# A change to a kernel

A Trainium2 kernel in raw Bass. Each change is traced through the code before it is run; then its result is given, and at the end why.

## The inputs

From the reference program:

~~~python
kernel_name = 'mk_dlrm_tower_d1_rec_r8_f79c23'
~~~

The reference program's inputs, by name, type and shape:

~~~text
r_dense_features: float32 [2048, 128]
ids: int32 [2048, 26]
tbl_0: float32 [1000, 128]
tbl_1: float32 [12500, 128]
tbl_2: float32 [1000, 128]
tbl_3: float32 [125000, 128]
tbl_4: float32 [1250, 128]
tbl_5: float32 [1000, 128]
tbl_6: float32 [12500, 128]
tbl_7: float32 [12500, 128]
tbl_8: float32 [1000, 128]
tbl_9: float32 [1250, 128]
tbl_10: float32 [1250, 128]
tbl_11: float32 [1000, 128]
tbl_12: float32 [1000, 128]
tbl_13: float32 [1250, 128]
tbl_14: float32 [12500, 128]
tbl_15: float32 [1000, 128]
tbl_16: float32 [12500, 128]
tbl_17: float32 [1000, 128]
tbl_18: float32 [12500, 128]
tbl_19: float32 [12500, 128]
tbl_20: float32 [1000, 128]
tbl_21: float32 [1000, 128]
tbl_22: float32 [1250, 128]
tbl_23: float32 [1000, 128]
tbl_24: float32 [1250, 128]
tbl_25: float32 [1000, 128]
W_top1: float32 [607, 512]
b_top1: float32 [512]
W_top2: float32 [512, 256]
b_top2: float32 [256]
W_top3: float32 [256, 1]
~~~

## The kernel

This version passes the check below. Lines that stand in the diff are not repeated here, as marked.

~~~python
import numpy as np
import concourse.bass as bass
from concourse import mybir
from contextlib import ExitStack
BATCH, DIM, TABLES = 2048, 128, 26
VOCAB = [1000, 12500, 1000, 125000, 1250, 1000, 12500, 12500, 1000, 1250, 1250, 1000, 1000, 1250,
         12500, 1000, 12500, 1000, 12500, 12500, 1000, 1000, 1250, 1000, 1250, 1000]
FEATURES = TABLES + 1
PAIRS = FEATURES * (FEATURES - 1) // 2
HIDDEN1, HIDDEN2 = 512, 256
BLOCK_LOOKUPS = [11] * 4
LOOKUPS, FEWEST = max(BLOCK_LOOKUPS), min(BLOCK_LOOKUPS)
LOOKED_UP = [t for t in range(TABLES) if VOCAB[t] == 1000][:LOOKUPS]
ORDER = [t + 1 for t in LOOKED_UP] + [t + 1 for t in range(TABLES) if t not in LOOKED_UP] + [0]
GATHERED = [f - 1 for f in ORDER[FEWEST:-1]]
SIDE = FEATURES - 1
BAND = 5
BLOCK = 512
def pair_list():
    pairs = []
    for r0 in range(0, SIDE - 1, BAND):
        pairs += [(r, s) for r in range(r0, r0 + BAND) for s in range(r0 + BAND - 1, SIDE)]
    pairs.append((SIDE - 1, SIDE - 1))
    for i in range(BAND - 1):
        pairs += [(r0 + i, s) for r0 in range(0, SIDE - 1, BAND) for s in range(r0 + i, r0 + BAND - 1)]
    return pairs
def pair_rows():
    rows = []
    for r, s in pair_list():
        a, b = sorted((ORDER[r], ORDER[s + 1]))
        rows.append(DIM + a * FEATURES - a * (a + 1) // 2 + (b - a - 1))
    assert len(set(rows)) == PAIRS
    return rows
def dlrm_tower(nc, dense, ids_gathered, ids_looked_up, tables, w1_dense, w1_pairs, b1, w2, b2, w3, out):
    fp32, fp32r = mybir.dt.float32, mybir.dt.float32r
    i32, i16, u32 = mybir.dt.int32, mybir.dt.int16, mybir.dt.uint32
    ALU, ACT = mybir.AluOpType, mybir.ActivationFunctionType
    TILE = 128
    TILES = BATCH // TILE
    BLOCKS = BATCH // BLOCK
    IN_BLOCK = BLOCK // TILE
    def grouped(features):
        n = -(-len(features) // 4)
        return [features[len(features) * e // n:len(features) * (e + 1) // n] for e in range(n)]
# ... lines 45 to 62 stand in the diff
        timed.append((time, len(timed), step))
    FIRST, LENGTH, GROUP_TIME = 98.0, 94.0, 5.0
    def begins(b):
        return 3.0 if b == 0 else 3.0 + FIRST + LENGTH * (b - 1)
    def ends(b):
        return begins(b) + (FIRST if b == 0 else LENGTH)
    def look_time(k, h):
# ... lines 70 to 76 stand in the diff
    for i in range(LOOKUPS):
        at(-20 + i, "load", i)
        at(-8 + 0.1 * i if i < 2 else look_time(i - 2, 1) - 0.1, "high", i)
        at(-7 + 0.1 * i if i < 2 else look_time(i - 2, 1) + 0.1, "low", i)
# ... lines 81 to 90 stand in the diff
        at(look_time(k, 1) + 0.01, "look_out", k)
    for t in range(TILES):
        for e in range(len(GROUP[t])):
            at(embed_time(t, e), "embed", t, e)
        before = GROUP_NO[t, len(GROUP[t]) - 1] - ROW_SLOTS
        at(embed_time(*GROUP_USES[before]) + 0.1 if before >= 0 else -3, "drow", t)
    for b in range(BLOCKS):
        first = b * IN_BLOCK
        last_rows = embed_time(first + IN_BLOCK - 1, len(GROUP[first]) - 1)
        at(last_rows - 3.0, "gram", first)
        at(last_rows + 0.4, "turn", first)
        at(last_rows + 0.5, "gram", first + 1)
        at(last_rows + 4.4, "gram", first + 2)
        at(last_rows + 4.5, "turn", first + 1)
        at(last_rows + 4.6, "pairs", first)
        at(last_rows + 8.5, "gram", first + 3)
        at(last_rows + 8.6, "turn", first + 2)
        at(last_rows + 8.7, "pairs", first + 1)
        at(last_rows + 12.7, "turn", first + 3)
        at(last_rows + 12.8, "pairs", first + 2)
        at(last_rows + 16.9, "pairs", first + 3)
# ... lines 112 to 126 stand in the diff
    last_step, through = [None] * EMB_BANKS, list(range(-EMB_BANKS, 0))
    for now, s in enumerate(STEPS):
        if s[0] in ("embed", "z") or (s[0] == "look" and s[2] == 0):
            i = through.index(min(through))
            emb_bank_of[s], emb_before[s] = i, last_step[i]
            last_step[i] = s
            through[i] = STEP_NO["look_out", s[1]] if s[0] == "look" else now
    placed = {s: i + 1 for i, s in enumerate(s for s in STEPS if s[0] in ("embed", "look_out"))}
    for b in range(1, BLOCKS):
        t = b * IN_BLOCK
        assert STEP_NO["l1", b - 1, 3] < STEP_NO["embed", t, len(GROUP[t]) - 1]
    ctx = ExitStack()
    with ctx:
        def sb(name, shape, dt=fp32):
            return ctx.enter_context(nc.sbuf_tensor(name, shape, dt))
        def sem(name):
            return ctx.enter_context(nc.semaphore(name))
        ident = sb("ident", [128, 128])
# ... lines 145 to 174 stand in the diff
        b2_sb = sb("b2_sb", [128, N2])
        row_number = sb("row_number", [128, CHUNKS])
        row_number_i = sb("row_number_i", [128, CHUNKS], i32)
        y_rows = sb("y_rows", [1, BLOCK])
        mix_ps, emb_ps = (ctx.enter_context(nc.psum_tensor(name, [128, 512 * GRAM_BANKS], fp32))
                          for name in ("mix_ps", "emb_ps"))
        gram_ps = [mix_ps, emb_ps]
        first_ids_in, ids_in = sem("first_ids_in"), sem("ids_in")
        rows_in = [sem(f"rows_in{s}") for s in range(ROW_SLOTS)]
        dense_in = [sem(f"dense_in{s}") for s in range(2)]
        raw_in = [sem(f"raw_in{i}") for i in range(LOOKUPS)]
        lids_in = [sem(f"lids_in{s}") for s in range(LIDS)]
        weights_in = sem("weights_in")
        y_out = sem("y_out")
        zeroed, const_ready = sem("zeroed"), sem("const_ready")
        hot_used = sem("hot_used")
# ... lines 191 to 216 stand in the diff
                engine.wait_ge(semaphore, count)
        def run(parts):
            for what, *n in STEPS:
                if what in parts:
                    parts[what](*n)
        def emb_bank(use):
            i = emb_bank_of[use]
            return emb_ps[:, 512 * i:512 * i + 512]
        def layer_bank(n):
            return mix_ps[:, 512 * n:512 * n + 512]
        def odd_before(step):
            return max([t + 1 for t in range(1, TILES, 2) if STEP_NO["gram", t] < STEP_NO[step]], default=0)
        def wait_emb_bank(engine, use):
            before = emb_before[use]
            if before is None or odd_before(before) < odd_before(use):
                wait(engine, turn_done, odd_before(use))
# ... lines 233 to 249 stand in the diff
                sp.dma_start(raw[:, i, 1, :], tables[LOOKED_UP[i]].rearrange("(p c) d -> p (c d)", c=CHUNKS)) \
                    .then_inc(raw_in[i], 16)
                if i == 2:
                    sp.dma_start(gather_ids[:, 1:TILES, :], ids_gathered[:, 1:TILES, :]).then_inc(ids_in, 16)
            def load_lids(k):
                wait(sp, hot_ready, CHUNKS * (k - LIDS + 1))
                b, i = LOOKS[k]
                sp.dma_start(lids[:, k % LIDS, :],
                             ids_looked_up[i:i + 1, b * BLOCK:(b + 1) * BLOCK].to_broadcast([128, BLOCK])) \
                    .then_inc(lids_in[k % LIDS], 16)
            def drow(t):
                use = GROUP_NO[t, len(GROUP[t]) - 1]
                wait(sp, embeds_done, use - ROW_SLOTS + 1)
# ... lines 263 to 275 stand in the diff
            sp.dma_start(gather_ids[:, 0, :], ids_gathered[:, 0, :]).then_inc(first_ids_in, 16)
            run({"load": load, "lids": load_lids, "drow": drow, "weights_load": weights_load})
        @block.gpsimd
        def _(pool):
            pool.memset(ident[:, :], 0.0).then_inc(zeroed, 1)
            pool.iota(row_number_i[:, :], pattern=[[1, CHUNKS]], base=0, channel_multiplier=CHUNKS) \
                .then_inc(zeroed, 1)
            pool.wait_ge(zeroed, 2)
            pool.affine_select(out=ident[:, :], in_=ident[:, :], compare_op=ALU.not_equal, fill=1.0,
                               base=0, pattern=[[-1, 128]], channel_multiplier=1).then_inc(const_ready, 1)
            pool.tensor_copy(row_number[:, :], row_number_i[:, :]).then_inc(const_ready, 1)
            pool.wait_ge(first_ids_in, 16)
            for t in range(TILES):
                if t == 1:
                    pool.wait_ge(ids_in, 16)
                if t % IN_BLOCK == 0:
                    wait(pool, grams_done, t)
                for e, group in enumerate(GROUP[t]):
                    use = GROUP_NO[t, e]
                    wait(pool, embeds_done, use - ROW_SLOTS + 1)
                    for q, f in enumerate(group):
                        if f < FEATURES - 1:
                            g = f - FEWEST
                            pool.indirect_dma_start(
                                out=rows[:, use % ROW_SLOTS, q, :], out_offset=None, in_=tables[GATHERED[g]],
                                in_offset=bass.IndirectOffsetOnAxis(ap=gather_ids[:, t, g:g + 1], axis=0),
                            ).then_inc(rows_in[use % ROW_SLOTS], 16)
        def rows_landed(use):
            return 16 * sum(len([f for f in GROUP[t][e] if f < FEATURES - 1])
                            for t, e in GROUP_USES[use % ROW_SLOTS:use + 1:ROW_SLOTS])
        @block.tensor
        def _(pe):
            def look(k, h):
                use, i = ("look", k, 0), LOOKS[k][1]
                bank = emb_bank(use)
                if h == 0:
                    wait_emb_bank(pe, use)
                    if k < LOOKUPS:
                        pe.wait_ge(table_low, k + 1)
                for c in range(h * CHUNKS // 2, (h + 1) * CHUNKS // 2):
                    n = k * CHUNKS + c
                    pe.wait_ge(hot_ready, n + 1)
                    cols = slice(DIM * c, DIM * c + DIM)
                    pe.matmul(bank[:, :], table_hl[:, i, 0, cols], hot[:, n % HOTS, :], start=(c == 0), stop=False)
                    pe.matmul(bank[:, :], table_hl[:, i, 1, cols], hot[:, n % HOTS, :],
                              start=False, stop=(c == CHUNKS - 1)).then_inc(hot_used, 1)
            def embed(t, e):
                use, n = ("embed", t, e), GROUP_NO[t, e]
                pe.wait_ge(rows_in[n % ROW_SLOTS], rows_landed(n))
                if e == len(GROUP[t]) - 1:
                    pe.wait_ge(dense_in[t % 2], 16 * (t // 2 + 1))
                wait_emb_bank(pe, use)
                for q in range(len(GROUP[t][e])):
                    last = pe.transpose(emb_bank(use)[:, 128 * q:128 * q + 128], rows[:, n % ROW_SLOTS, q, :], ident[:, :])
                last.then_inc(embeds_done, 1)
            def gram(t):
                b = t // IN_BLOCK
                pe.wait_ge(emb_placed, max(
                    [placed["look_out", k] for k in range(len(LOOKS)) if LOOKS[k][0] == b] +
                    [placed["embed", t, e] for e in range(len(GROUP[t]))]))
                wait(pe, turn_done, t - 1)
                if t % IN_BLOCK == 0 and b > 0:
                    pe.wait_ge(y_ready, b)
# ... lines 339 to 345 stand in the diff
                        col = 512 * (q // IN_BANK) + 2 * SIDE * (q % IN_BANK)
                        last = pe.matmul(gram_ps[t % 2][64 * g:64 * g + 64, col:col + 2 * SIDE],
                                         emb[:, at_pair + 1:at_pair + 65],
                                         bass.AP(emb, at_pair, [[EMB_WIDE, 128], [SECOND, 2], [1, SIDE]]),
                                         start=True, stop=True)
                last.then_inc(grams_done, 1)
            def z(b, c):
                use = ("z", b, c)
                if c == 0:
                    pe.wait_ge(pairs_done, (b + 1) * IN_BLOCK)
                wait_emb_bank(pe, use)
                for t in range(IN_BLOCK):
                    last = pe.transpose(emb_bank(use)[0:KCH[c], TILE * t:TILE * t + TILE],
                                        pairs[:, t, 128 * c:128 * c + KCH[c]], ident[:, :])
# ... lines 360 to 396 stand in the diff
                    last = pe.matmul(layer_bank(2)[0:1, :], w3_sb[:, m:m + 1], h2[:, m, :], start=(m == 0), stop=(m == N2 - 1))
                last.then_inc(l3_full, 1)
            pe.wait_ge(const_ready, 2)
            pe.wait_ge(gaps_zeroed, 2)
            for _ in range(WARM_UP):
                pe.matmul(mix_ps[:, 0:128], ident[:, :], ident[:, :], start=True, stop=True)
            run({"look": look, "embed": embed, "gram": gram, "z": z, "l1": l1, "l2": l2, "l3": l3})
        @block.scalar
        def _(act):
            def high(i):
                act.wait_ge(raw_in[i], 16)
                act.activation(table_hl[:, i, 0, :], raw[:, i, 1, :], ACT.Copy).then_inc(table_high, 1)
            def look_out(k):
                b, i = LOOKS[k]
                act.wait_ge(hot_used, CHUNKS * (k + 1))
                bank = emb_bank(("look", k, 0))
                act.activation(bass.AP(emb, i, [[EMB_WIDE, 128], [PAIR_WIDE, BLOCK // 2], [SECOND, 2]]),
                               bank.rearrange("p (u e) -> p u e", e=2), ACT.Copy).then_inc(emb_placed, 1)
            def embed(t, e):
                use = ("embed", t, e)
# ... lines 417 to 466 stand in the diff
                wait(act, y_out, 16 * b)
                act.activation(y_rows[:, :].rearrange("p (g q e) -> p g q e", q=32, e=2),
                               layer_bank(2)[0:1, :].rearrange("p (g e q) -> p g q e", e=2, q=32),
# ... lines 470 to 486 stand in the diff
            def low(i):
                dve.wait_ge(table_high, i + 1)
                dve.tensor_tensor(table_hl[:, i, 1, :], raw[:, i, 1, :], table_hl[:, i, 0, :].bitcast(fp32),
                                  ALU.subtract).then_inc(table_low, 1)
# ... lines 491 to 552 stand in the diff
    ids = np.asarray(inputs["ids"])
    w1 = np.asarray(inputs["W_top1"])
    low_ids = np.ascontiguousarray(ids[:, LOOKED_UP].T).view(np.int16)[:, 0::2]
    arrays = {
        "dense": np.ascontiguousarray(inputs["r_dense_features"]),
        "ids_gathered": np.ascontiguousarray(ids[:, GATHERED].reshape(-1, 128, len(GATHERED)).transpose(1, 0, 2)),
        "ids_looked_up": np.ascontiguousarray(low_ids),
        "w1_dense": np.ascontiguousarray(np.concatenate([w1[:DIM], w1[DIM + PAIRS:]])),
        "w1_pairs": np.ascontiguousarray(w1[pair_rows()]),
        "b1": np.ascontiguousarray(np.asarray(inputs["b_top1"]).reshape(-1, 128).T),
        "w2": np.ascontiguousarray(inputs["W_top2"]),
        "b2": np.ascontiguousarray(np.asarray(inputs["b_top2"]).reshape(-1, 128).T),
        "w3": np.ascontiguousarray(np.asarray(inputs["W_top3"]).reshape(-1, 128).T),
    }
    for t in range(TABLES):
        table = np.asarray(inputs[f"tbl_{t}"])
        fill = 1024 - VOCAB[t] if t in LOOKED_UP else 0
        arrays[f"table{t}"] = np.ascontiguousarray(np.pad(table, ((0, fill), (0, 0))))
    nc = bacc.Bacc("TRN2", target_bir_lowering=False, num_devices=1, dynamic_dma_scratch_size=4096)
    ap = {name: nc.dram_tensor(name, a.shape, mybir.dt.from_np(a.dtype), kind="ExternalInput").ap()
          for name, a in arrays.items()}
    out = nc.dram_tensor("y", (BATCH, 1), mybir.dt.float32, kind="ExternalOutput").ap()
    dlrm_tower(nc, ap["dense"], ap["ids_gathered"], ap["ids_looked_up"],
               [ap[f"table{t}"] for t in range(TABLES)], ap["w1_dense"], ap["w1_pairs"],
               ap["b1"], ap["w2"], ap["b2"], ap["w3"], out)
    return run_bass_kernel_spmd(nc, [arrays], core_ids=[0]).results[0]["y"]
~~~

## The check

Each version is built for the chip and then run in the instruction-level simulator with its race detector on. The run must end, and the outputs must be finite and agree with the reference within bounds. A version can fail by a data race, a semaphore race, a deadlock, NaN or inf, wrong values, a read of memory that it has not written, or a refusal by the build. The simulator fills memory that was never written with NaN and refuses most reads of bytes that still belong to an earlier tile.

## Change 1, to the kernel above

~~~diff
--- before.py
+++ after.py
@@ -45,18 +45,16 @@
     GROUP = [grouped(list(range(BLOCK_LOOKUPS[t // IN_BLOCK], FEATURES))) for t in range(TILES)]
     GROUP_USES = [(t, e) for t in range(TILES) for e in range(len(GROUP[t]))]
     GROUP_NO = {use: n for n, use in enumerate(GROUP_USES)}
-    ROW_SLOTS = 5
+    ROW_SLOTS = 8
     WARM_UP = 22
     CHUNKS = 8
     GRAM_BANKS, IN_BANK = 4, 8
     SECOND, PAIR_WIDE = 32, 59
     KCH = [128, 128, PAIRS - 256, DIM]
     N1, N2 = HIDDEN1 // 128, HIDDEN2 // 128
-    HOTS = 6
-    LIDS = 2
+    HOTS = 10
+    LIDS = 3
     EMB_BANKS = 4
-    Z_SLOTS = H1_SLOTS = 2
-    PAIR_SLOTS = 4
     LOOKS = [(b, i) for b in range(BLOCKS) for i in range(BLOCK_LOOKUPS[b])]
     timed = []
     def at(time, *step):
@@ -70,7 +68,7 @@
         b, i = LOOKS[k]
         if b == 0:
             return 9.0 + 5.3 * (i + h / 2)
-        return begins(b) + 9.6 + 5.6 * (i + h / 2)
+        return begins(b) + 4.8 + 5.8 * (i + h / 2)
     def embed_time(t, e):
         g = GROUP_NO[t, e] - GROUP_NO[t // IN_BLOCK * IN_BLOCK, 0]
         return begins(t // IN_BLOCK) + GROUP_TIME * (g + 1) + 2.9
@@ -81,10 +79,7 @@
     at(-5, "weights_load")
     for k in range(len(LOOKS)):
         at(look_time(k - LIDS, 1) + 2.0 if k >= LIDS else -30 + k, "lids", k)
-        if k and LOOKS[k][1] == 0:
-            at(begins(LOOKS[k][0]) + 7.0, "hots", k, 0)
-        else:
-            at(look_time(k - 1, 1) + 0.02 if k else -6.5, "hots", k, 0)
+        at(max(look_time(k - 1, 1) + 0.02, begins(LOOKS[k][0]) + 4.0) if k else -6.5, "hots", k, 0)
         at(look_time(k, 0) + 0.02 if k else -6.4, "hots", k, 1)
         for h in range(2):
             at(look_time(k, h), "look", k, h)
@@ -112,15 +107,14 @@
         after = ends(b)
         at(after + 0.1, "l1", b, 3)
         for c in range(3):
-            at(after + 6.5 + 0.1 * c, "z", b, c)
-            at(after + 8.5 + 3.0 * c, "l1", b, c)
+            at(after + 5.0 + 0.1 * c, "z", b, c)
+            at(after + 6.5 + 4.0 * c, "l1", b, c)
         for n in range(N1):
-            at(after + (15.0 + 0.7 * n if n < H1_SLOTS else 19.6 + 2.2 * (n - H1_SLOTS)), "h1", b, n)
-            at(after + 19.5 + 2.2 * n, "l2", b, n)
-        at(after + 27.5, "h2", b)
-        at(after + 28.5, "l3", b)
-    for j in range(6):
-        at(58 + 2 * j, "weights", j)
+            at(after + 16.0 + 1.0 * n, "h1", b, n)
+            at(after + 18.6 + 1.8 * n, "l2", b, n)
+        at(after + 25.5, "h2", b)
+        at(after + 27.0, "l3", b)
+    at(58, "weights")
     STEPS = [step for _, _, step in sorted(timed)]
     STEP_NO = {step: i for i, step in enumerate(STEPS)}
     emb_bank_of, emb_before = {}, {}
@@ -145,30 +139,22 @@
         EMB_WIDE = BLOCK // 2 * PAIR_WIDE + 8
         emb = sb("emb", [128, EMB_WIDE])
         room_at = nc.sbuf_base
-        room = sb("room", [128, 2 * (H1_SLOTS + Z_SLOTS) * BLOCK])
-        h1h = nc.alloc_sbuf_tensor_at("h1h", [128, H1_SLOTS, BLOCK], fp32r, offset=room_at)
-        h1l = nc.alloc_sbuf_tensor_at("h1l", [128, H1_SLOTS, BLOCK], fp32r, offset=room_at + H1_SLOTS * BLOCK * 4)
-        z_at = room_at + 2 * H1_SLOTS * BLOCK * 4
-        zh = nc.alloc_sbuf_tensor_at("zh", [128, Z_SLOTS, BLOCK], fp32r, offset=z_at)
-        zl = nc.alloc_sbuf_tensor_at("zl", [128, Z_SLOTS, BLOCK], fp32r, offset=z_at + Z_SLOTS * BLOCK * 4)
-        h2 = nc.alloc_sbuf_tensor_at("h2", [128, N2, BLOCK], fp32, offset=z_at)
-        w1_stage = nc.alloc_sbuf_tensor_at("w1_stage", [128, 5, HIDDEN1], fp32, offset=room_at)
-        w2_stage = nc.alloc_sbuf_tensor_at("w2_stage", [128, N1, HIDDEN2], fp32, offset=room_at + 5 * HIDDEN1 * 4)
+        room = sb("room", [128, 2 * SIDE * 32 + N1 * BLOCK])
+        turned = nc.alloc_sbuf_tensor_at("turned", [128, 2, SIDE, 32], fp32, offset=room_at)
+        z_x = nc.alloc_sbuf_tensor_at("z_x", [128, 3, BLOCK], fp32, offset=room_at)
+        h2 = nc.alloc_sbuf_tensor_at("h2", [128, N2, BLOCK], fp32, offset=room_at)
+        h1_at = room_at + 2 * SIDE * 32 * 4
+        pairs = nc.alloc_sbuf_tensor_at("pairs", [128, IN_BLOCK, PAIRS], fp32, offset=h1_at)
+        h1_x = nc.alloc_sbuf_tensor_at("h1_x", [128, N1, BLOCK], fp32, offset=h1_at)
+        w1_stage = nc.alloc_sbuf_tensor_at("w1_stage", [128, HIDDEN1], fp32, offset=h1_at)
         table_at = nc.sbuf_base
         table_hl = sb("table_hl", [128, LOOKUPS, 2, CHUNKS * DIM], fp32r)
         raw = nc.alloc_sbuf_tensor_at("raw", [128, LOOKUPS, 2, CHUNKS * DIM], fp32, offset=table_at)
         rows = sb("rows", [128, ROW_SLOTS, 4, DIM])
-        hot_at = nc.sbuf_base
         hot = sb("hot", [128, HOTS, BLOCK], fp32r)
-        turned = nc.alloc_sbuf_tensor_at("turned", [128, 2, SIDE, 32], fp32, offset=hot_at)
-        pairs = nc.alloc_sbuf_tensor_at("pairs", [128, PAIR_SLOTS, PAIRS], fp32, offset=hot_at + 2 * SIDE * 32 * 4)
         lids = sb("lids", [128, LIDS, BLOCK], i16)
-        dense_h = sb("dense_h", [128, BLOCK], fp32r)
-        dense_l = sb("dense_l", [128, BLOCK], fp32r)
-        w1h = sb("w1h", [128, 4, HIDDEN1], fp32r)
-        w1l = sb("w1l", [128, 4, HIDDEN1], fp32r)
-        w2h = sb("w2h", [128, N1, HIDDEN2], fp32r)
-        w2l = sb("w2l", [128, N1, HIDDEN2], fp32r)
+        w1_sb = sb("w1_sb", [128, 4, HIDDEN1])
+        w2_sb = sb("w2_sb", [128, N1, HIDDEN2])
         gather_ids = sb("gather_ids", [128, TILES, len(GATHERED)], i32)
         w3_sb = sb("w3_sb", [128, N2])
         b1_sb = sb("b1_sb", [128, N1])
@@ -191,26 +177,21 @@
         embeds_done = sem("embeds_done")
         grams_done = sem("grams_done")
         z_full = sem("z_full")
-        l1_done, h1_full = sem("l1_done"), sem("h1_full")
+        dense_used, h1_full = sem("dense_used"), sem("h1_full")
         l2_done = sem("l2_done")
         l3_full = sem("l3_full")
         table_high = sem("table_high")
         emb_placed = sem("emb_placed")
         pairs_done = sem("pairs_done")
-        z_high = sem("z_high")
-        h1_high = sem("h1_high")
+        z_ready = sem("z_ready")
+        h1_ready = sem("h1_ready")
         h2_ready = sem("h2_ready")
         y_ready = sem("y_ready")
-        w_high = sem("w_high")
-        stage_zeroed, w1_sum = sem("stage_zeroed"), sem("w1_sum")
+        w1_sum = sem("w1_sum")
         gaps_zeroed = sem("gaps_zeroed")
         table_low = sem("table_low")
         hot_ready = sem("hot_ready")
-        turn_done = sem("turn_done")
-        dense_low = sem("dense_low")
-        z_low = sem("z_low")
-        h1_low = sem("h1_low")
-        w_low = sem("w_low")
+        all_turned, turn_done = sem("all_turned"), sem("turn_done")
         block = ctx.enter_context(nc.Block())
         def wait(engine, semaphore, count):
             if count > 0:
@@ -233,17 +214,10 @@
             elif before[0] == "look":
                 engine.wait_ge(emb_placed, placed["look_out", before[1]])
             elif before[0] == "z":
-                engine.wait_ge(z_low, 3 * before[1] + before[2] + 1)
-            elif before[2] == len(GROUP[before[1]]) - 1:
-                engine.wait_ge(dense_low, before[1] + 1)
+                engine.wait_ge(z_ready, 3 * before[1] + before[2] + 1)
             else:
                 engine.wait_ge(emb_placed, placed[before])
-        def dense_part(dense_x, t):
-            return dense_x[:, t % IN_BLOCK * TILE:t % IN_BLOCK * TILE + TILE]
-        def by_turn(x):
-            return x.rearrange("p (g e q) -> p g q e", g=2, e=2)
-        def by_number(x):
-            return x.rearrange("p (g q e) -> p g q e", g=2, e=2)
+        dense_part = bass.AP(emb, FEATURES - 1, [[EMB_WIDE, 128], [32 * PAIR_WIDE, BLOCK // 64], [SECOND, 2], [PAIR_WIDE, 32]])
         @block.sync
         def _(sp):
             def load(i):
@@ -263,13 +237,12 @@
                 sp.dma_start(rows[:, use % ROW_SLOTS, len(GROUP[t][-1]) - 1, :], dense[t * TILE:(t + 1) * TILE, :]) \
                     .then_inc(dense_in[t % 2], 16)
             def weights_load():
-                sp.dma_start(w1_stage[:, 0, :], w1_pairs[0:128, :]).then_inc(weights_in, 16)
-                sp.dma_start(w1_stage[:, 1, :], w1_pairs[128:256, :]).then_inc(weights_in, 16)
-                sp.wait_ge(stage_zeroed, 1)
-                sp.dma_start(w1_stage[0:KCH[2], 2, :], w1_pairs[256:PAIRS, :]).then_inc(weights_in, 16)
-                sp.dma_start(w1_stage[:, 3, :], w1_dense[0:DIM, :]).then_inc(weights_in, 16)
-                sp.dma_start(w1_stage[:, 4, :], w1_dense[DIM:2 * DIM, :]).then_inc(weights_in, 16)
-                sp.dma_start(w2_stage[:, :, :], w2.rearrange("(c p) n -> p c n", p=128)).then_inc(weights_in, 16)
+                sp.dma_start(w1_sb[:, 0, :], w1_pairs[0:128, :]).then_inc(weights_in, 16)
+                sp.dma_start(w1_sb[:, 1, :], w1_pairs[128:256, :]).then_inc(weights_in, 16)
+                sp.dma_start(w1_sb[0:KCH[2], 2, :], w1_pairs[256:PAIRS, :]).then_inc(weights_in, 16)
+                sp.dma_start(w1_sb[:, 3, :], w1_dense[0:DIM, :]).then_inc(weights_in, 16)
+                sp.dma_start(w1_stage[:, :], w1_dense[DIM:2 * DIM, :]).then_inc(weights_in, 16)
+                sp.dma_start(w2_sb[:, :, :], w2.rearrange("(c p) n -> p c n", p=128)).then_inc(weights_in, 16)
                 sp.dma_start(w3_sb[:, :], w3).then_inc(weights_in, 16)
                 sp.dma_start(b1_sb[:, :], b1).then_inc(weights_in, 16)
                 sp.dma_start(b2_sb[:, :], b2).then_inc(weights_in, 16)
@@ -339,7 +312,6 @@
                 if t % IN_BLOCK == 1:
                     pe.wait_ge(emb_placed, max(placed["embed", u, e] for u in range(t - 1, t + 3)
                                                for e in range(len(GROUP[u]))))
-                    pe.wait_ge(dense_low, (b + 1) * IN_BLOCK)
                 for q in range(32):
                     for g in range(2):
                         at_pair = (t % IN_BLOCK * 64 + 32 * g + q) * PAIR_WIDE
@@ -360,37 +332,28 @@
                 last.then_inc(z_full, 1)
             def l1(b, c):
                 if c == 3:
-                    high, low = dense_h[:, :], dense_l[:, :]
+                    x = dense_part
                     if b == 0:
-                        pe.wait_ge(w_low, 6)
+                        pe.wait_ge(weights_in, 16 * 9)
+                        pe.wait_ge(w1_sum, 1)
                     pe.wait_ge(turn_done, b * IN_BLOCK + 3)
-                    pe.wait_ge(dense_low, (b + 1) * IN_BLOCK)
                 else:
-                    slot = (3 * b + c) % Z_SLOTS
-                    high, low = zh[0:KCH[c], slot, :], zl[0:KCH[c], slot, :]
-                    pe.wait_ge(z_low, 3 * b + c + 1)
-                k = KCH[c]
+                    x = z_x[0:KCH[c], c, :]
+                    pe.wait_ge(z_ready, 3 * b + c + 1)
                 for n in range(N1):
-                    cols = slice(128 * n, 128 * n + 128)
-                    pe.matmul(layer_bank(n), w1h[0:k, c, cols], high, start=(c == 3), stop=False)
-                    pe.matmul(layer_bank(n), w1l[0:k, c, cols], high, start=False, stop=False)
-                    last = pe.matmul(layer_bank(n), w1h[0:k, c, cols], low, start=False, stop=(c == 2))
+                    last = pe.matmul(layer_bank(n), w1_sb[0:KCH[c], c, 128 * n:128 * n + 128], x,
+                                     start=(c == 3), stop=(c == 2))
                     if c == 2:
                         last.then_inc(h1_full, 1)
-                if c < 2:
-                    last.then_inc(l1_done, 1)
+                if c == 3:
+                    last.then_inc(dense_used, 1)
             def l2(b, n):
-                slot = n % H1_SLOTS
-                if n == 0:
-                    pe.wait_ge(h1_low, N1 * b + N2)
-                else:
-                    pe.wait_ge(h1_low, N1 * b + n + 1)
+                pe.wait_ge(h1_ready, N1 * b + max(n + 1, N2))
                 for m in range(N2):
-                    cols = slice(128 * m, 128 * m + 128)
-                    pe.matmul(layer_bank(m), w2h[:, n, cols], h1h[:, slot, :], start=(n == 0), stop=False)
-                    pe.matmul(layer_bank(m), w2l[:, n, cols], h1h[:, slot, :], start=False, stop=False)
-                    last = pe.matmul(layer_bank(m), w2h[:, n, cols], h1l[:, slot, :], start=False, stop=(n == N1 - 1))
-                last.then_inc(l2_done, 1)
+                    last = pe.matmul(layer_bank(m), w2_sb[:, n, 128 * m:128 * m + 128], h1_x[:, n, :],
+                                     start=(n == 0), stop=(n == N1 - 1))
+                    if n == N1 - 1:
+                        last.then_inc(l2_done, 1)
             def l3(b):
                 pe.wait_ge(h2_ready, N2 * (b + 1))
                 for m in range(N2):
@@ -417,50 +380,43 @@
                 bank, n, first = emb_bank(use), len(GROUP[t][e]), GROUP[t][e][0]
                 act.wait_ge(embeds_done, GROUP_NO[t, e] + 1)
                 if e == len(GROUP[t]) - 1:
-                    act.activation(by_turn(dense_part(dense_h, t)), by_number(bank[:, 128 * n - 128:128 * n]), ACT.Copy)
+                    wait(act, dense_used, t // IN_BLOCK)
                 at_pair = t % IN_BLOCK * 64 * PAIR_WIDE
                 act.activation(bass.AP(emb, at_pair + first, [[EMB_WIDE, 128], [PAIR_WIDE, 64], [SECOND, 2], [1, n]]),
                                bank[:, 0:128 * n].rearrange("p (k u e) -> p u e k", k=n, e=2), ACT.Copy) \
                     .then_inc(emb_placed, 1)
             def pair_copies(t):
                 act.wait_ge(turn_done, t + 1)
-                slot, pair_slot, col = t % 2, t % PAIR_SLOTS, 0
+                if t == 0:
+                    act.wait_ge(w1_sum, 1)
+                slot, col = t % 2, 0
                 for r0 in range(0, SIDE - 1, BAND):
                     wide = SIDE - (r0 + BAND - 1)
-                    act.activation(pairs[:, pair_slot, col:col + BAND * wide].rearrange("p (r s) -> p r s", r=BAND),
+                    act.activation(pairs[:, t % IN_BLOCK, col:col + BAND * wide].rearrange("p (r s) -> p r s", r=BAND),
                                    turned[:, slot, r0:r0 + BAND, r0 + BAND - 1:SIDE], ACT.Copy)
                     col += BAND * wide
-                act.activation(pairs[:, pair_slot, col:col + 1], turned[:, slot, SIDE - 1, SIDE - 1:SIDE], ACT.Copy)
+                act.activation(pairs[:, t % IN_BLOCK, col:col + 1], turned[:, slot, SIDE - 1, SIDE - 1:SIDE], ACT.Copy)
                 col += 1
                 for i in range(BAND - 1):
                     wide = BAND - 1 - i
                     last = act.activation(
-                        pairs[:, pair_slot, col:col + BAND * wide].rearrange("p (k s) -> p k s", k=BAND),
+                        pairs[:, t % IN_BLOCK, col:col + BAND * wide].rearrange("p (k s) -> p k s", k=BAND),
                         bass.AP(turned, slot * SIDE * 32 + 33 * i, [[2 * SIDE * 32, 128], [33 * BAND, BAND], [1, wide]]),
                         ACT.Copy)
                     col += BAND * wide
                 assert col == PAIRS
                 last.then_inc(pairs_done, 1)
             def z(b, c):
-                use, i = ("z", b, c), 3 * b + c
-                act.wait_ge(z_full, i + 1)
-                if i == 0:
-                    act.wait_ge(w_low, 6)
-                if c == 0:
-                    wait(act, l3_full, b)
-                if c == 2:
-                    act.wait_ge(l1_done, 2 * b + 1)
-                act.activation(zh[0:KCH[c], i % Z_SLOTS, :], emb_bank(use)[0:KCH[c], :], ACT.Copy).then_inc(z_high, 1)
+                act.wait_ge(z_full, 3 * b + c + 1)
+                act.activation(z_x[0:KCH[c], c, :], emb_bank(("z", b, c))[0:KCH[c], :], ACT.Copy).then_inc(z_ready, 1)
             def h1(b, n):
                 act.wait_ge(h1_full, N1 * b + n + 1)
-                if n >= H1_SLOTS:
-                    act.wait_ge(l2_done, N1 * b + n - H1_SLOTS + 1)
-                bank = layer_bank(n)
-                act.activation(h1h[:, n % H1_SLOTS, :], bank, ACT.Relu, bias=b1_sb[:, n:n + 1])
-                act.activation(bank, bank, ACT.Relu, bias=b1_sb[:, n:n + 1]).then_inc(h1_high, 1)
+                if b == 0 and n == 0:
+                    act.wait_ge(weights_in, 16 * 9)
+                act.activation(h1_x[:, n, :], layer_bank(n), ACT.Relu, bias=b1_sb[:, n:n + 1]).then_inc(h1_ready, 1)
             def h2_out(b):
-                act.wait_ge(l2_done, N1 * (b + 1))
                 for m in range(N2):
+                    act.wait_ge(l2_done, N2 * b + m + 1)
                     act.activation(h2[:, m, :], layer_bank(m), ACT.Relu, bias=b2_sb[:, m:m + 1]).then_inc(h2_ready, 1)
             def l3(b):
                 act.wait_ge(l3_full, b + 1)
@@ -470,17 +426,8 @@
                                ACT.Copy).then_inc(y_ready, 1)
                 act.wait_ge(y_ready, b + 1)
                 act.dma_start(out[b * BLOCK:(b + 1) * BLOCK, :].rearrange("s o -> o s"), y_rows[:, :]).then_inc(y_out, 16)
-            def weights(j):
-                act.wait_ge(weights_in, 16 * 9)
-                if j == 3:
-                    act.wait_ge(w1_sum, 1)
-                if j < 4:
-                    act.activation(w1h[:, j, :], w1_stage[:, j, :], ACT.Copy).then_inc(w_high, 1)
-                else:
-                    half = slice(2 * (j - 4), 2 * (j - 4) + 2)
-                    act.activation(w2h[:, half, :], w2_stage[:, half, :], ACT.Copy).then_inc(w_high, 1)
             run({"high": high, "look_out": look_out, "embed": embed, "pairs": pair_copies, "z": z,
-                 "h1": h1, "h2": h2_out, "l3": l3, "weights": weights})
+                 "h1": h1, "h2": h2_out, "l3": l3})
             act.wait_ge(y_out, 16 * BLOCKS)
         @block.vector
         def _(dve):
@@ -491,62 +438,32 @@
             def hots(k, h):
                 if h == 0:
                     dve.wait_ge(lids_in[k % LIDS], 16 * (k // LIDS + 1))
-                    b, i = LOOKS[k]
-                    if i == 0:
-                        wait(dve, z_full, 3 * b)
                 for c in range(h * CHUNKS // 2, (h + 1) * CHUNKS // 2):
                     n = k * CHUNKS + c
                     wait(dve, hot_used, n - HOTS + 1)
                     dve.tensor_scalar(hot[:, n % HOTS, :], lids[:, k % LIDS, :],
                                       row_number[:, c:c + 1], None, ALU.is_equal).then_inc(hot_ready, 1)
-            def embed(t, e):
-                if e < len(GROUP[t]) - 1:
-                    return
-                use, n = ("embed", t, e), len(GROUP[t][e])
-                dve.wait_ge(emb_placed, placed[use])
-                dve.tensor_tensor(by_turn(dense_part(dense_l, t)), by_number(emb_bank(use)[:, 128 * n - 128:128 * n]),
-                                  by_turn(dense_part(dense_h, t)).bitcast(fp32), ALU.subtract).then_inc(dense_low, 1)
             def turn(t):
                 dve.wait_ge(grams_done, t + 1)
                 wait(dve, pairs_done, t - 1)
-                for j in range(4):
-                    part = slice(32 * j, 32 * j + 32)
+                for part, right in ((slice(0, 128), 0), (slice(32, 64), 1), (slice(96, 128), 1)):
                     banks = gram_ps[t % 2][part, :].rearrange("p (h x) -> p h x", h=GRAM_BANKS)
                     grams = banks[:, :, 0:2 * SIDE * IN_BANK].rearrange("p h (q r) -> p r h q", r=2 * SIDE)
                     last = dve.transpose(
                         turned[part, t % 2, :, :].rearrange("p r (h q) -> p r h q", h=GRAM_BANKS).bitcast(u32),
-                        grams[:, SIDE * (j % 2):SIDE * (j % 2) + SIDE].bitcast(u32))
+                        grams[:, SIDE * right:SIDE * right + SIDE].bitcast(u32))
+                    if not right:
+                        last.then_inc(all_turned, 1)
+                        dve.wait_ge(all_turned, t + 1)
                 last.then_inc(turn_done, 1)
-            def z(b, c):
-                use, i = ("z", b, c), 3 * b + c
-                dve.wait_ge(z_high, i + 1)
-                part, slot = slice(0, KCH[c]), i % Z_SLOTS
-                dve.tensor_tensor(zl[part, slot, :], emb_bank(use)[part, :], zh[part, slot, :].bitcast(fp32),
-                                  ALU.subtract).then_inc(z_low, 1)
-            def h1(b, n):
-                dve.wait_ge(h1_high, N1 * b + n + 1)
-                slot = n % H1_SLOTS
-                dve.tensor_tensor(h1l[:, slot, :], layer_bank(n), h1h[:, slot, :].bitcast(fp32),
-                                  ALU.subtract).then_inc(h1_low, 1)
-            def weights(j):
-                if j == 0:
-                    dve.wait_ge(weights_in, 16 * 9)
-                    dve.tensor_tensor(w1_stage[:, 3, :], w1_stage[:, 3, :], w1_stage[:, 4, :], ALU.add) \
-                        .then_inc(w1_sum, 1)
-                dve.wait_ge(w_high, j + 1)
-                if j < 4:
-                    dve.tensor_tensor(w1l[:, j, :], w1_stage[:, j, :], w1h[:, j, :].bitcast(fp32), ALU.subtract) \
-                        .then_inc(w_low, 1)
-                else:
-                    half = slice(2 * (j - 4), 2 * (j - 4) + 2)
-                    dve.tensor_tensor(w2l[:, half, :], w2_stage[:, half, :], w2h[:, half, :].bitcast(fp32),
-                                      ALU.subtract).then_inc(w_low, 1)
-            dve.memset(w1_stage[:, 2, :], 0.0).then_inc(stage_zeroed, 1)
+            def weights():
+                dve.wait_ge(weights_in, 16 * 9)
+                dve.tensor_tensor(w1_sb[:, 3, :], w1_sb[:, 3, :], w1_stage[:, :], ALU.add).then_inc(w1_sum, 1)
             dve.memset(bass.AP(emb, FEATURES, [[EMB_WIDE, 128], [PAIR_WIDE, BLOCK // 2], [1, SECOND - FEATURES]]),
                        0.0).then_inc(gaps_zeroed, 1)
             dve.memset(emb[:, BLOCK // 2 * PAIR_WIDE:EMB_WIDE], 0.0).then_inc(gaps_zeroed, 1)
             dve.wait_ge(const_ready, 2)
-            run({"low": low, "hots": hots, "embed": embed, "turn": turn, "z": z, "h1": h1, "weights": weights})
+            run({"low": low, "hots": hots, "turn": turn, "weights": weights})
 def kernel(**inputs):
     import concourse.bacc as bacc
     from concourse.bass_utils import run_bass_kernel_spmd
~~~

### Trace

1. Hunks in order.
 - Constants: `ROW_SLOTS` 5 to 8, `HOTS` 6 to 10, `LIDS` 2 to 3; `Z_SLOTS`, `H1_SLOTS`, `PAIR_SLOTS` go.
 - Schedule: look times, `hots` times, the times of `z`, `l1`, `h1`, `l2`, `h2`, `l3`, and a single `weights` step at 58.
 - SBUF: `room` now holds `turned`, `z_x`, `h2` (at `room_at`) and `pairs`, `h1_x`, `w1_stage` (at `h1_at`); `w1_sb`, `w2_sb` replace the high and low weights; `dense_h`, `dense_l` go.
 - Semaphores: `dense_used`, `z_ready`, `h1_ready`, `all_turned` come; the high/low families go.
 - `wait_emb_bank`, `dense_part`, `weights_load`, and the `gram` wait on `dense_low` change.
 - PE `l1`, `l2`; ACT `embed`, `pair_copies`, `z`, `h1`, `h2_out`; DVE `hots`, `turn`, `weights` are rewritten; DVE `embed`, `z`, `h1` go.

2. Space, in bytes per partition.
 - ident 512, emb 15112·4 = 60448, room (1664+2048)·4 = 14848, table_hl 90112, rows 16384, hot 20480, lids 3072, w1_sb 8192, w2_sb 4096, gather_ids 16·15·4 = 960, small tensors 96, y_rows 2048. The sum is 221248.
 - Of 229376, 4096 is scratch, leaving about 225,100. The margin is about 3,800, and the old total was 223808, so the new one is smaller.
 - Inside `room`: `turned` is 6656, `z_x` 6144, `h2` 4096, all within 6656. `pairs` is 4·351·4 = 5616 and `h1_x` 8192, within 8192. Fits.

3. Does `dense_part` name the right columns?
 - Turned partition is 64g+32e+q for sample 64g+2q+e. The AP starts at 26 and walks (t,g) by 32·59, e by 32, q by 59, giving moving column 128t+64g+32e+q.
 - That is the column order that `z` gives by transposing `pairs`. Position 26 is `ORDER[-1]` = 0, the dense feature. Values agree.

4. Are the dense columns overwritten too soon?
 - Only the last group writes columns 26 and 58. ACT does `wait(act, dense_used, t // IN_BLOCK)`, and PE increments `dense_used` on the last matmul of `l1(b, 3)`.
 - For t=4 it needs 1. `l1(0,3)` stands at ends(0)+0.1, before `embed(4,3)`, as the printed assert demands. Ordered.

5. The removed `wait(dve, z_full, 3 * b)` in `hots` also delayed `look_out` of the next block, which writes `emb` under grams of the previous one. Is that still held?
 - `look(11,0)` is now at begins(1)+4.8, ahead of `z(0,0)`. Its bank was last used before `gram(3)`, so `wait_emb_bank` issues `wait(engine, turn_done, 4)`, and turn 3 waited for `grams_done` 4.
 - `look_out` waits for `hot_used` from those matmuls. The write stays behind the grams.

6. Aliases in `room`, for t=4.
 - `turn(4)` writes over `z_x` and `h2` after `grams_done` 5; `gram(4)` does `pe.wait_ge(y_ready, b)` with b=1, so `l3(0)` has finished with `h2`, and `l1`, `l2` before it with `z_x` and `h1_x`.
 - `pair_copies(0)` over `w1_stage` waits for `w1_sum` 1. `z_x` over `turned` waits for `z_full`, which PE raises only after `pairs_done`. `h1` over `pairs` waits for `h1_full`, after all z transposes. Each overlap has its wait.

7. Weights: nine DMAs reach 144, matching `16 * 9`. DVE sums into `w1_sb[:, 3, :]` and PE waits for both semaphores at b=0, c=3. Rows 95 to 127 of chunk 2 are never read, since the slice is `0:KCH[c]`.

8. `turn`: the first transpose fills all 128 partitions with the left half, `all_turned` reaches t+1, then quadrants 1 and 3 are rewritten from the right half. The PSUM columns read are all written by the 64-row gram outputs. The two writes are ordered by the wait.

9. `lids`, `hot`: `load_lids(k)` needs `hot_ready` 8(k−2), supplied by `hots(k-3,1)`. `hots(k,1)`, last chunk, needs `hot_used` 8k−2, from `look(k-1,1)`. Both providers stand earlier in STEPS. `drow(t)` with eight slots needs `embeds_done` 4t−4, from `embed(t-2,3)`, also earlier.

10. Layers: `l2` n=0 needs h1_ready 4b+2 (h1 1 at 17.0, before 18.6); n=3 needs 4b+4 (19.0, before 24.0). `l2_done` rises twice per block and `h2_out` asks for 2b+m+1. `h2` at 25.5 and `l3` at 27.0 follow. Counts close.

11. `z` moved from after+6.5 to after+5.0. Does every `z` step still follow the last `pairs` step of its block? Both run on ACT's one in-order stream.
 - The unchanged line is `at(last_rows + 16.9, "pairs", first + 3)`. With 16 features in 4 groups per tile, `embed_time(first + 3, 3)` has g = 15, so last_rows = begins + 5·16 + 2.9 = begins + 82.9. `pairs(first+3)` stands at begins + 99.8.
 - Block 0: ends = begins + 98, so `z(0,0)` stands at begins + 103.0, after 99.8. Good.
 - Block 1: ends = begins + 94, so `z(1,0..2)` stand at begins + 99.0, 99.1, 99.2, before `pairs(7)` at 99.8. The old 6.5 gave 100.5.

12. Follow block 1 through.
 - `run` on ACT walks STEPS: pairs 4, 5, 6 (at begins + 87.5, 91.6, 95.7), then z(1,0), then pairs 7.
 - ACT in `z(1,0)` does `act.wait_ge(z_full, 3 * b + c + 1)`, that is 4. `z_full` stands at 3 after block 0.
 - The fourth increment is PE's `z(1,0)`, whose first act is `pe.wait_ge(pairs_done, (b + 1) * IN_BLOCK)`, that is 8.
 - `pairs_done` stands at 7. The eighth increment is the last activation of `pair_copies(7)`, which sits on ACT behind the blocked wait. No other engine raises `pairs_done` or `z_full` in the printed code.
 - ACT waits for PE and PE waits for ACT; the cycle does not depend on timing. The printed assert covers only `l1` against `embed`, so it does not stop the build of the steps.

13. Could anything come first? Steps 3 to 10 show no race, unwritten read or refusal in block 0, and none before the z of block 1. The Trainium skill states strict FIFO for the ScalarE queue, so `pair_copies(7)` cannot pass the waiting `z`. The deadlock is certain on every schedule, met in the second block. The forecast is a hang.

Verdict before the run: it deadlocks (chance of passing: 3 in 100).

### Result

The version deadlocked.

~~~text
DeadlockException: Deadlock detected!
simulate(): machine quiescent with 19 timeline(s) still parked — deadlock:
  core 0 I-149: parked on SemWait { wait: SyncWait { sync_type: semaphore, id: 148, ant_name: Some("hot_ready"), wait_mode: sem_ge_imm, wait_value: Some(192), wait_reg: None }, receive_overhead_ns: 0 }
  core 0 I-2370: parked on SemWait { wait: SyncWait { sync_type: semaphore, id: 140, ant_name: Some("pairs_done"), wait_mode: sem_ge_imm, wait_value: Some(8), wait_reg: None }, receive_overhead_ns: 12 }
  core 0 I-4024: parked on SemWait { wait: SyncWait { sync_type: semaphore, id: 133, ant_name: Some("z_full"), wait_mode: sem_ge_imm, wait_value: Some(4), wait_reg: None }, receive_overhead_ns: 8 }
[cut]
~~~

## Trying a fix

Steps 11 and 12 found it: `pairs_done` 8 is PE's wait in `z(1,0)`, and `z_full` 4 is ACT's. `hot_ready` 192 is SP's `load_lids(26)`, starved downstream; the other timelines are cut. A repair must put each `z` after its block's last `pairs`, still before `l1`.

~~~diff
--- before.py
+++ after.py
@@ -108,5 +108,5 @@
         at(after + 0.1, "l1", b, 3)
         for c in range(3):
-            at(after + 5.0 + 0.1 * c, "z", b, c)
+            at(after + 6.0 + 0.1 * c, "z", b, c)
             at(after + 6.5 + 4.0 * c, "l1", b, c)
         for n in range(N1):
~~~

In blocks 1 to 3 `z` now stands at begins + 100.0 to 100.2, after `pairs` at 99.8 and before `l1` at 100.5. No PE `look` or `embed` step is crossed: the next block's stand at its begins + 4.8, 7.7 and 7.9. Counts and space stay as they were. The remaining risk is a fault in the layers of block 1 or later that the deadlock hid; block 0 passed through the same waits, so that risk is small. Chance of passing: 93 in 100.

The patched version passed the check.

The run confirms that the order of `z` and `pairs` was the fault and that no second one hid behind it in the simulator; the patched version was not run on a chip. The patch cures the cycle and adds no wait. It gives up 1.0 of the 1.5 by which the change had moved `z` earlier. Its margin over `pairs` is 0.2 in schedule units, and no assert guards it.

## Why change 1 failed

The rule: an in-order engine must not wait for what its own later instruction enables. The cycle comes from the code; strict FIFO for ScalarE comes from the Trainium skill's TensorE page. Before the change the offset 6.5 put `z` at begins + 100.5, 0.7 behind the last `pairs`. A chip would hang too by that rule (not run).

The trace in hindsight. The forecast was right. Step 11 decided it, with `z` ahead of `pairs(7)` in the list, and step 12 then named `pairs_done` 8 and `z_full` 4, which the message prints. Recounted: the 221248 bytes, the 223808 bytes before, the lids, hot and `drow` counts, and the layer times all hold. Step 1 is loose where it says that the high/low families go, since `table_high` and `table_low` stay. The failing result settles which wait cycle comes first. The orderings of steps 4 to 8 rest on the patched version, which keeps those lines and was clean in the simulator.

To carry over. When scheduled step times move in a kernel whose engines issue from one sorted list, compare the consumer's time with its last producer's on the same engine for the first block and for a later one, since the block lengths (98 and 94 here) can differ.
